# Second-half routing batches regrouped to 8, 16, 16 and 24 columns, with the schedule on VectorE, ScalarE, TensorE and GpSimd moved to match

A Trainium2 kernel in raw Bass, reviewed for correctness before it was run.

## The reference

~~~python
import numpy as np
import jax
import jax.numpy as jnp
def _softmax(x, axis=-1):
    return jax.nn.softmax(x, axis=axis)
def _gelu(x):
    return jax.nn.gelu(x, approximate=True)
def _silu(x):
    return jax.nn.silu(x)
def _sigmoid(x):
    return jax.nn.sigmoid(x)
def _layernorm(x, axis=-1, eps=1e-05):
    m = jnp.mean(x, axis=axis, keepdims=True)
    v = jnp.var(x, axis=axis, keepdims=True)
    return (x - m) / jnp.sqrt(v + eps)
def _scatter_add(tgt, idx, src, axis=0):
    return tgt.at[idx].add(src)
def _segment_sum(src, seg, n):
    return jax.ops.segment_sum(src, seg, n)
kernel_name = 'mk_metaformer_d1_conv_nhwc256_r2_9c6d52'
def setup_inputs(seed: int=0):
    np.random.seed(seed)
    _w = jnp.asarray
    def _rec_inputs():
        import jax
        import jax.numpy as jnp
        _gk = jax.random.key(seed)
        x = -0.0003929 + 0.9999 * jax.random.normal(jax.random.fold_in(_gk, 1), (1, 256, 64, 128), jnp.float32)
        return x
    x = _rec_inputs()
    def _L0_conv_setup():
        import jax, jax.numpy as jnp
        import numpy as np
        E = 128
        C = 64
        B, NP, NC = (1, 256, 64)
        def layernorm(x, w, b, eps=1e-05):
            m = jnp.mean(x, axis=-1, keepdims=True)
            v = jnp.mean(jnp.square(x - m), axis=-1, keepdims=True)
            return (x - m) * jax.lax.rsqrt(v + eps) * w + b
        key = jax.random.key(seed)
        ks = jax.random.split(key, 12)
        s = 0.02
        return {'z': jax.random.normal(ks[0], (B, NP, NC, E), jnp.float32), 'protein_pair': jax.random.normal(ks[1], (B, NP, NP, C), jnp.float32), 'compound_pair': jax.random.normal(ks[2], (B, NC, NC, C), jnp.float32), 'z_mask': jax.random.randint(ks[3], (B, NP, NC, 1), 0, 2).astype(jnp.float32), 'ln_w': jnp.ones((E,), jnp.float32), 'ln_b': jnp.zeros((E,), jnp.float32), 'lnc_w': jnp.ones((C,), jnp.float32), 'lnc_b': jnp.zeros((C,), jnp.float32), 'gate_w': jax.random.normal(ks[4], (E, C), jnp.float32) * s, 'gate_b': jnp.zeros((C,), jnp.float32), 'lin_w': jax.random.normal(ks[5], (E, C), jnp.float32) * s, 'lin_b': jnp.zeros((C,), jnp.float32), 'eg_w': jax.random.normal(ks[6], (E, E), jnp.float32) * s, 'eg_b': jnp.zeros((E,), jnp.float32), 'as_w': jax.random.normal(ks[7], (C, E), jnp.float32) * s, 'as_b': jnp.zeros((E,), jnp.float32)}
    _L0_conv_all = _L0_conv_setup()
    _L0_conv_in = {k: v for k, v in _L0_conv_all.items() if k in ('protein_pair', 'compound_pair', 'z_mask', 'ln_w', 'ln_b', 'lnc_w', 'lnc_b', 'gate_w', 'gate_b', 'lin_w', 'lin_b', 'eg_w', 'eg_b', 'as_w', 'as_b')}
    del _L0_conv_all
    def _L0_ffn_setup():
        import jax, jax.numpy as jnp
        import numpy as np
        TOP_K = 2
        LN_EPS = 1e-05
        key = jax.random.key(seed)
        ks = jax.random.split(key, 8)
        B, S, D, E, H = (16, 512, 128, 8, 512)
        x = jax.random.normal(ks[0], (B, S, D), dtype=jnp.float32)
        Wr = jax.random.normal(ks[1], (D, E), dtype=jnp.float32) * 0.1
        br = jnp.zeros((E,), dtype=jnp.float32)
        ln_g = jnp.ones((E, D), dtype=jnp.float32)
        ln_b = jnp.zeros((E, D), dtype=jnp.float32)
        W1 = jax.random.normal(ks[2], (E, D, H), dtype=jnp.float32) * (1.0 / np.sqrt(D))
        b1 = jnp.zeros((E, H), dtype=jnp.float32)
        W2 = jax.random.normal(ks[3], (E, H, D), dtype=jnp.float32) * (1.0 / np.sqrt(H))
        b2 = jnp.zeros((E, D), dtype=jnp.float32)
        return {'x': x, 'Wr': Wr, 'br': br, 'ln_g': ln_g, 'ln_b': ln_b, 'W1': W1, 'b1': b1, 'W2': W2, 'b2': b2}
    _L0_ffn_all = _L0_ffn_setup()
    _L0_ffn_in = {k: v for k, v in _L0_ffn_all.items() if k in ('Wr', 'br', 'ln_g', 'ln_b', 'W1', 'b1', 'W2', 'b2')}
    del _L0_ffn_all
    return {'x': x, 'L0_conv_protein_pair': _L0_conv_in['protein_pair'], 'L0_conv_compound_pair': _L0_conv_in['compound_pair'], 'L0_conv_z_mask': _L0_conv_in['z_mask'], 'L0_conv_ln_w': _L0_conv_in['ln_w'], 'L0_conv_ln_b': _L0_conv_in['ln_b'], 'L0_conv_lnc_w': _L0_conv_in['lnc_w'], 'L0_conv_lnc_b': _L0_conv_in['lnc_b'], 'L0_conv_gate_w': _L0_conv_in['gate_w'], 'L0_conv_gate_b': _L0_conv_in['gate_b'], 'L0_conv_lin_w': _L0_conv_in['lin_w'], 'L0_conv_lin_b': _L0_conv_in['lin_b'], 'L0_conv_eg_w': _L0_conv_in['eg_w'], 'L0_conv_eg_b': _L0_conv_in['eg_b'], 'L0_conv_as_w': _L0_conv_in['as_w'], 'L0_conv_as_b': _L0_conv_in['as_b'], 'L0_ffn_Wr': _L0_ffn_in['Wr'], 'L0_ffn_br': _L0_ffn_in['br'], 'L0_ffn_ln_g': _L0_ffn_in['ln_g'], 'L0_ffn_ln_b': _L0_ffn_in['ln_b'], 'L0_ffn_W1': _L0_ffn_in['W1'], 'L0_ffn_b1': _L0_ffn_in['b1'], 'L0_ffn_W2': _L0_ffn_in['W2'], 'L0_ffn_b2': _L0_ffn_in['b2']}
def reference(x, L0_conv_protein_pair, L0_conv_compound_pair, L0_conv_z_mask, L0_conv_ln_w, L0_conv_ln_b, L0_conv_lnc_w, L0_conv_lnc_b, L0_conv_gate_w, L0_conv_gate_b, L0_conv_lin_w, L0_conv_lin_b, L0_conv_eg_w, L0_conv_eg_b, L0_conv_as_w, L0_conv_as_b, L0_ffn_Wr, L0_ffn_br, L0_ffn_ln_g, L0_ffn_ln_b, L0_ffn_W1, L0_ffn_b1, L0_ffn_W2, L0_ffn_b2):
    import jax
    import jax.numpy as jnp
    def _L0_conv_ref(z, protein_pair, compound_pair, z_mask, ln_w, ln_b, lnc_w, lnc_b, gate_w, gate_b, lin_w, lin_b, eg_w, eg_b, as_w, as_b):
        import jax, jax.numpy as jnp
        import numpy as np
        E = 128
        C = 64
        B, NP, NC = (1, 256, 64)
        def layernorm(x, w, b, eps=1e-05):
            m = jnp.mean(x, axis=-1, keepdims=True)
            v = jnp.mean(jnp.square(x - m), axis=-1, keepdims=True)
            return (x - m) * jax.lax.rsqrt(v + eps) * w + b
        z = layernorm(z, ln_w, ln_b)
        ab = jax.nn.sigmoid(z @ gate_w + gate_b) * (z @ lin_w + lin_b) * z_mask
        g = jax.nn.sigmoid(z @ eg_w + eg_b)
        block1 = jnp.einsum('bikc,bkjc->bijc', protein_pair, ab)
        block2 = jnp.einsum('bikc,bjkc->bijc', ab, compound_pair)
        out = g * (layernorm(block1 + block2, lnc_w, lnc_b) @ as_w + as_b) * z_mask
        return out
    def _L0_ffn_ref(x, Wr, br, ln_g, ln_b, W1, b1, W2, b2):
        import jax, jax.numpy as jnp
        import numpy as np
        TOP_K = 2
        LN_EPS = 1e-05
        B, S, D = x.shape
        N = B * S
        xt = x.reshape(N, D)
        logits = xt @ Wr + br
        probs = jax.nn.softmax(logits, axis=-1)
        top_p, top_idx = jax.lax.top_k(probs, TOP_K)
        weights = top_p / top_p.sum(axis=-1, keepdims=True)
        mu = xt.mean(axis=-1, keepdims=True)
        var = ((xt - mu) ** 2).mean(axis=-1, keepdims=True)
        xn = (xt - mu) * jax.lax.rsqrt(var + LN_EPS)
        xe = xn[None, :, :] * ln_g[:, None, :] + ln_b[:, None, :]
        h = jax.nn.gelu(jnp.einsum('end,edh->enh', xe, W1) + b1[:, None, :], approximate=False)
        y = jnp.einsum('enh,ehd->end', h, W2) + b2[:, None, :]
        y_tok = jnp.transpose(y, (1, 0, 2))
        sel = jnp.take_along_axis(y_tok, top_idx[:, :, None], axis=1)
        out = (weights[:, :, None] * sel).sum(axis=1)
        return out.reshape(B, S, D)
    def _gn(v, G=32, eps=1e-05):
        B_, H_, W_, C_ = v.shape
        g = v.reshape(B_, H_, W_, G, C_ // G)
        m = jnp.mean(g, axis=(1, 2, 4), keepdims=True)
        s = jnp.var(g, axis=(1, 2, 4), keepdims=True)
        return ((g - m) / jnp.sqrt(s + eps)).reshape(v.shape)
    def _ln_c(v, eps=1e-06):
        m = jnp.mean(v, axis=-1, keepdims=True)
        s = jnp.var(v, axis=-1, keepdims=True)
        return (v - m) / jnp.sqrt(s + eps)
    def _ln_t(v, eps=1e-05):
        m = jnp.mean(v, axis=-1, keepdims=True)
        s = jnp.var(v, axis=-1, keepdims=True)
        return (v - m) / jnp.sqrt(s + eps)
    def _to_tokens(v):
        B_, H_, W_, C_ = v.shape
        return v.reshape(B_, H_ * W_, C_)
    def _from_tokens(t, like):
        return t.reshape(like.shape)
    x = x + _L0_conv_ref(_ln_c(x), L0_conv_protein_pair, L0_conv_compound_pair, L0_conv_z_mask, L0_conv_ln_w, L0_conv_ln_b, L0_conv_lnc_w, L0_conv_lnc_b, L0_conv_gate_w, L0_conv_gate_b, L0_conv_lin_w, L0_conv_lin_b, L0_conv_eg_w, L0_conv_eg_b, L0_conv_as_w, L0_conv_as_b)
    t = _to_tokens(x)
    t = t + _L0_ffn_ref(_ln_t(t), L0_ffn_Wr, L0_ffn_br, L0_ffn_ln_g, L0_ffn_ln_b, L0_ffn_W1, L0_ffn_b1, L0_ffn_W2, L0_ffn_b2)
    x = _from_tokens(t, x)
    return x
_drawn_inputs = setup_inputs
def setup_inputs(seed=0):
    import zlib
    import numpy as np
    out = dict(_drawn_inputs(seed))
    spreads = {'L0_conv_ln_w': (1.0, 0.2),
     'L0_conv_ln_b': (0.0, 0.361),
     'L0_conv_lnc_w': (1.0, 0.2),
     'L0_conv_lnc_b': (0.0, 0.434),
     'L0_conv_gate_b': (0.0, 0.506),
     'L0_conv_lin_b': (0.0, 0.1),
     'L0_conv_eg_b': (0.0, 0.429),
     'L0_conv_as_b': (0.0, 0.1),
     'L0_ffn_br': (0.0, 0.1),
     'L0_ffn_ln_g': (1.0, 0.2),
     'L0_ffn_ln_b': (0.0, 0.1),
     'L0_ffn_b1': (0.0, 0.1),
     'L0_ffn_b2': (0.0, 0.1)}
    factors = {}
    for name, (base, spread) in spreads.items():
        noise = np.random.default_rng([zlib.crc32(name.encode()), seed]).standard_normal(out[name].shape)
        drawn = base * np.exp(spread * noise) if base else spread * noise
        out[name] = jnp.asarray(drawn.astype(out[name].dtype))
    for name, factor in factors.items():
        out[name] = (out[name] * factor).astype(out[name].dtype)
    return out
~~~

## The kernel before

This version passed the check below.

Parts that the change does not touch are left out, as marked.

~~~python
import numpy as np
import concourse.bass as bass
from concourse import mybir
from contextlib import ExitStack
f32 = mybir.dt.float32
bf16 = mybir.dt.bfloat16
ALU = mybir.AluOpType
ACT = mybir.ActivationFunctionType
AX = mybir.AxisListType
P = 128
NP, NC, E, C = 256, 64, 128, 64
IC = NP // P
TG = 4
GROUPS = IC * NC // TG
GH = GROUPS // IC
NE, D, H = 8, 128, 512
HC = H // P
N = NP * NC
LISTS = 2
NG = LISTS * NE
HALVES = 2
TR = HALVES * P
CAP = N + TR
CT = CAP // TR
RING = 8
CUT = (N + (NE - 1) * (TR - 1)) // TR
TILES = LISTS * CUT
SCALE = 16.0
XB = 4
XLAG = 6
XRING = 12
PIECES = P // 8
BANKS = C // 4
ROW = D + 8
ROW2 = ROW + D
R1, RS, SH, WLO, WHI, TOK, POS = range(D, D + 7)
BATCHES = ((0, 0, 32), (0, 32, NC), (1, 0, 16), (1, 16, 32), (1, 32, 48), (1, 48, NC))
FIRST = 24
GR = 3
BIG = 3.0e38
f16 = mybir.dt.float16
i32 = mybir.dt.int32
u32 = mybir.dt.uint32
def by_step(count, stages, then={}):
    for n in range(count + max(lag for lag, _ in stages)):
        for lag, stage in stages:
            if 0 <= n - lag < count:
                stage(n - lag)
        for extra in then.get(n, ()):
            extra()
def two_lists(eng, stages, depth, before=None, always=None):
    longest = max(lag for lag, _ in stages)
    for second, low, high in ((0, 0, CUT), (1, CUT, TILES)):
        def step(n, u):
            if before:
# ... lines 56 to 68 left out
def build(nc, x, pp, cp, z_mask, ln_w, ln_b, lnc_w, lnc_b, gate_w, gate_b, lin_w, lin_b, eg_w, eg_b,
          as_w, as_b, Wr, br, ffn_g, ffn_b, W1, b1, W2, b2, out, g_dram, row_dram, row2_dram):
    with ExitStack() as ctx:
        def sb(name, shape, dt=f32):
            return ctx.enter_context(nc.sbuf_tensor(name, shape, dt))
        def sem(name):
            return ctx.enter_context(nc.semaphore(name))
        PPb = sb("PPb", [P, P, IC * C])
        AB = sb("AB", [P, IC, C, NC])
        ABT = sb("ABT", [P, C // 2, P])
        CPz = sb("CPz", [P, C, NC])
        PPc = PPb[:, :, :].rearrange("p a b -> p (a b)").rearrange("p (q i) -> p q i", q=IC * C)
        B = sb("B", [P, NC, C])
        CPraw = B
        rows = sb("rows", [P, NC, ROW])
        rowsf = rows[:, :, :].rearrange("p j r -> p (j r)")
        xr = rowsf[:, 0:XRING * TG * E].rearrange("p (s t e) -> p s t e", s=XRING, t=TG)
        PPs0 = rowsf[:, 6144:8192].rearrange("p (s i q) -> p s i q", s=2, i=8)
        NT = XB * TG
        xst = rowsf[:, 8192:8384].rearrange("p (s t v) -> p s t v", s=2, t=NT)
        xm = rowsf[:, 8384:8544].rearrange("p (s v t) -> p s v t", s=2, v=5)
        xvv, xrs, xsc, xsh = (rowsf[:, 8544 + 32 * k:8576 + 32 * k].rearrange("p (s t) -> p s t", s=2) for k in range(4))
        work = sb("work", [P, 5632])
        zh = work[:, 0:1024].rearrange("p (s t e) -> p s t e", s=2, t=TG)
        zT = work[:, 1024:2048].rearrange("p (s t e) -> p s t e", s=2, t=TG)
        x1T = work[:, 2048:3072].rearrange("p (s t e) -> p s t e", s=2, t=TG)
        sg = work[:, 2048:5120].rearrange("p (s t c) -> p s t c", s=4, t=TG)
        gr = work[:, 4096:5632].rearrange("p (s t e) -> p s t e", s=GR, t=TG)
        zB, zTB = (work[:, a:a + 512].rearrange("p (s e) -> p s e", s=2) for a in (0, 512))
        NB = NC - FIRST
        bst = work[:, 1024:1024 + 6 * NB].rearrange("p (j v) -> p j v", v=6)
        bm = work[:, 1264:1264 + 5 * NB].rearrange("p (v j) -> p v j", v=5)
        bvv, bq, brs, btmp = (work[:, 1464 + NB * k:1464 + NB * (k + 1)] for k in range(4))
        bsc, bsh = work[:, 3920:3984], work[:, 3984:4048]
        x1st = sb("x1st", [P, NC, 6])
        x1own = (work[:, 1024:1440], AB[:, :, :, :].rearrange("p h c j -> p (h c j)")[:, 6656:7072])
        x1ms = [a[:, 0:160].rearrange("p (v j) -> p v j", v=5) for a in x1own]
        x1vs, x1qs, x1rs, x1ts = ([a[:, 160 + 64 * k:224 + 64 * k] for a in x1own] for k in range(4))
        half = sb("half", [P, XB * TG])
        Mk = sb("Mk", [P, IC * NC])
        Wz = sb("Wz", [P, 2 * C + E])
        colv = sb("colv", [P, 8])
# ... lines 111 to 116 left out
        K8 = sb("K8", [P, NE])
        K8i = work[:, 5600:5608].bitcast(i32)
        ABTf = ABT[:, :, :].rearrange("p a i -> p (a i)")
        Lm, L2 = ABTf[:, 0:P], ABTf[0:C, P:2 * P]
# ... lines 121 to 125 left out
        L = work[:, 3072:3584].rearrange("p (j e) -> p j e", e=NE)
        M1, M2, S1, S2, DL, LT, PA, PB, PT, PU = range(10)
        idx = sb("idx", [P, NC], u32)
        tot = sb("tot", [P, NG], bf16)
        run = sb("run", [P, NG])
        IG = sb("IG", [P, NG])
        IGi = work[:, 5568:5568 + NG].bitcast(i32)
        tri = sb("tri", [P, P], bf16)
        allone = sb("allone", [P, P], bf16)
        meanw = sb("meanw", [P, P])
        pad, pad2 = work[:, 2048:2048 + HALVES * ROW], work[:, 2320:2320 + HALVES * ROW2]
        tokid = sb("tokid", [P, IC, NC], i32)
        tau = sb("tau", [P, 1])
        taui = work[:, 5608:5609].bitcast(i32)
        nti = work[:, 0:2 * NG].bitcast(i32).rearrange("p (v g) -> p v g", v=2)
        ntf = work[:, 64:64 + 3 * NG].rearrange("p (v g) -> p v g", v=3)
        below, ends_below = work[:, 128:128 + NG], work[:, 192:192 + NG]
        NQ = LISTS
        group, passed, Q = work[:, 256:256 + NQ], work[:, 264:264 + NQ], work[:, 272:272 + 2 * NQ]
        gbM = sb("gbM", [2 * NE, 2 * NE])
        TAIL, FSTEPS = 25, 15
        first_row = work[0:1, 1024:1024 + TILES].bitcast(i32)
        EFRONT = 3
        EROWS = TILES + EFRONT + RING
        experts = work[0:1, 1408:1408 + EROWS].bitcast(i32)
        class Choice:
            def __init__(self, nj, keep):
                self.eqs = work[:, 1024:1024 + NE * nj].rearrange("p (j e) -> p j e", e=NE)
                self.oh = work[:, 1280:1280 + NE * nj].rearrange("p (j e) -> p j e", e=NE)
                self.rank = work[:, 1024:1024 + NG * nj].rearrange("p (g j) -> p g j", g=NG)
                self.ohp = work[:, 1536:1536 + NG * nj // 2].bitcast(bf16).rearrange("p (g j) -> p g j", g=NG)
                self.keep = keep[:, 0:NG * nj // 2].bitcast(bf16).rearrange("p (g j) -> p g j", g=NG)
                self.m12 = work[:, 3584:3584 + 10 * nj].rearrange("p (v j) -> p v j", v=10)
                self.base = work[:, 3904:3904 + NG]
        flat = PPb[:, :, :].rearrange("p a b -> p (a b)")
        W1h = flat[:, 0:4096].bitcast(f16).rearrange("p (e r h) -> p e r h", e=NE, r=2)
        W2h = flat[:, 4096:8192].bitcast(f16).rearrange("p (e r k d) -> p e r k d", e=NE, r=2, k=HC)
        W1s = flat[:, 8192:12288].rearrange("p (e h) -> p e h", e=NE)
        W2s = flat[:, 12288:16384].rearrange("p (e k d) -> p e k d", e=NE, k=HC)
        b1b = CPz[:, :, :].rearrange("p c j -> p (c j)")
        ABf = AB[:, :, :, :].rearrange("p h c j -> p (h c j)")
        b2s = ABf[0:1, 0:NE * D]
        b2p = ABf[0:1, 1024:2560].bitcast(bf16).rearrange("p (r n) -> p r n", r=3)
        b23 = ABf[:, 2560:3072].bitcast(bf16)
        choices = {32: Choice(32, work[:, 1792:2048]), 16: Choice(16, ABf[:, 4480:4608])}
        gbn = ABf[0:2 * NE, 3072:3200]
        gbT = ABf[:, 3200:3216]
        Am = ABf[:, 3328:4352].rearrange("p (e m) -> p e m", e=NE)
        Hf = ABf[:, 0:2 * H].rearrange("p (b h) -> p b h", b=HALVES)
        Hp = ABf[:, 4608:6656].bitcast(f16).rearrange("p (s r h) -> p s r h", s=4, r=2)
        Bf = B[:, :, :].rearrange("p j c -> p (j c)")
        Rw = rowsf[:, 0:RING * HALVES * ROW2].rearrange("p (s b r) -> p s b r", s=RING, b=HALVES)
        xTp = Bf[:, 3200:3712].bitcast(f16).rearrange("p (s r t) -> p s r t", s=2, r=2)
        ps = [ctx.enter_context(nc.psum_tensor(f"ps{i}", [P, 512], f32)) for i in range(8)]
        S = {n: sem(n) for n in (
            "w_loaded w2_loaded mk_loaded v_setup p_setup t_setup cp_loaded cp_done "
            "pp_copied x_norm x_norm2 x_step x_shift x_scaled x_var x_rs zT_psum zT_copied proj_done sig_done ab_done "
            "abT_psum abT_copied blk_done blk_copied "
            "b_step b_var b_root b_ready b_norm bT_psum bT_copied as_done as_mul x1_done x1_var x1_root "
            "x1T_psum x1T_copied logit_psum logit_done "
            "tail w_given rank_psum keep_set tail_done "
            "table Q_done tbl_psum cnt_done tbl_done pads_out pad_set "
            "gbM_step f_step ft_setup gb_kept am_done w1_sum w1_high w2_high b3f_dma "
# ... lines 189 to 194 left out
        x_in = [sem(f"x_in{u}") for u in range(4)]
        scattered = [sem(f"scattered{b}") for b in range(len(BATCHES))]
        fw_loaded = sem("fw_loaded")
        h_psum, h_full, h_parts = ([sem(f"{name}{q}") for q in range(2)] for name in ("h_psum", "h_full", "h_parts"))
# ... lines 199 to 201 left out
        HB = (2, 3, 6, 7)
# ... lines 203 to 208 left out
        def _(sp):
            ppv = pp.rearrange("o (i h) (k g) c -> k (o h) i (g c)", h=IC, g=IC)
            def pp_piece(h, n, u):
                slots = PPs1 if h else PPs0
                sp.dma_start(slots[:, u, :, :], ppv[:, h, bass.ds(n * 8, 8), :]).then_inc(pp_in[h][u], 16)
            xg = x3.rearrange("h p (n t) e -> h p n (t e)", t=TG)
# ... lines 215 to 280 left out
            def load_tile(n, u, second):
                if not isinstance(n, int) or n >= RING:
                    sp.wait_ge(o_stored[u], (n // RING) * (16 * HALVES))
                if isinstance(n, int) and n == CUT:
                    for v in range(RING):
                        sp.wait_ge(o_stored[v], 16 * HALVES * len(range(v, CUT, RING)))
                table, width = (row2_dram, ROW2) if second else (row_dram, ROW)
                first = sp.value_load(first_row[:, bass.ds(n, 1)], min_val=0, max_val=NE * CT)
                sp.dma_start(Rw[:, u, :, 0:width], table[bass.ds(first * TR, TR), :].rearrange("(p b) r -> p b r", b=HALVES)).then_inc(r_loaded[u], 16)
            two_lists(sp, [(0, load_tile)], RING)
        @block.gpsimd
        def _(pool):
# ... lines 293 to 296 left out
            pool.iota(taui[:, :], pattern=[[1, 1]], base=0, channel_multiplier=1).then_inc(s.p_setup, 1)
            pool.iota(tokid[:, :, :], pattern=[[NC, IC], [1, NC]], base=0, channel_multiplier=IC * NC).then_inc(s.p_setup, 1)
            pool.memset(tri[:, :], 1.0).then_inc(s.p_setup, 1)
            pool.memset(allone[:, :], 1.0).then_inc(s.p_setup, 1)
# ... lines 301 to 323 left out
            for n in range(GROUPS):
                x_norms(n)
                if n % XB == 1 and n // XB + 1 < GROUPS // XB:
                    x_power(n // XB + 1)
            def set_keep(nj, n):
                keep = choices[nj].keep
                pool.memset(keep, 1.0).then_inc(s.keep_set, 1)
                pool.wait_ge(s.keep_set, 2 * n + 1)
                pool.memset(keep[:, :, 0:1], 0.0).then_inc(s.keep_set, 1)
            def scatter(b):
                _, j0, j1 = BATCHES[b]
                pool.wait_ge(s.tail_done, b + 1)
                for j in range(j0, j1):
                    pool.indirect_dma_start(row_dram, bass.IndirectOffsetOnAxis(ap=idx[:, j:j + 1], axis=0),
                                            rows[:, j, :], None).then_inc(scattered[b], 16)
            pool.wait_ge(s.blk_done, BANKS)
            set_keep(32, 0)
            scatter(0)
            scatter(1)
            pool.wait_ge(s.blk_done, 2 * BANKS)
            set_keep(16, 1)
            scatter(2)
            scatter(3)
            scatter(4)
            pool.wait_ge(s.tail_done, 6)
            pool.memset(pad, 0.0).then_inc(s.pad_set, 1)
            pool.memset(pad2, 0.0).then_inc(s.pad_set, 1)
            pool.wait_ge(s.pad_set, 2)
            for blank in (pad, pad2):
                pool.memset(blank.rearrange("p (b r) -> p b r", b=HALVES)[:, :, TOK:POS + 1].bitcast(i32), 1 << 20).then_inc(s.pad_set, 1)
            scatter(5)
            last_token = pool.to_reg(N - 1)
            last_row = pool.to_reg(NE * CAP - 1)
            def store_tile(n, u, second):
                for b in range(HALVES):
                    pool.wait_ge(y_done[b], n + 1)
                    pool.sem_inc(s.store_next, 1)
                    at = TOK if second else POS
                    pool.indirect_dma_start(out_rows if second else row2_dram,
                                            bass.IndirectOffsetOnAxis(ap=Rw[:, u, b, at:at + 1].bitcast(u32), axis=0),
                                            Rw[:, u, b, 0:D] if second else Rw[:, u, b, :], None,
                                            bounds_check=last_token if second else last_row, oob_is_err=False).then_inc(o_stored[u], 16)
            two_lists(pool, [(3, store_tile)], 1)
            for u in range(RING):
                pool.wait_ge(o_stored[u], 16 * HALVES * len(range(u, TILES, RING)))
        @block.scalar
        def _(act):
            col = lambda a: a.rearrange("(p o) -> p o", o=1)
            row = lambda a: a.rearrange("(o n) -> o n", o=1)
            with nc.allow_non_contiguous_dma(reason="vectors of weights"):
                act.dma_start(Mk[:, :].rearrange("p (h j) -> p h j", h=IC),
                              z_mask.rearrange("o (p h) j u -> p (o h) (j u)", p=P)).then_inc(s.mk_loaded, 16)
# ... lines 376 to 392 left out
            def pp_copy(h, m, u):
                slots = PPs1 if h else PPs0
                act.activation(PPc[:, :, bass.ds(m * 8, 8)], slots[:, u, :, :].rearrange("p i q -> p q i"), ACT.Copy).then_inc(s.pp_copied, 1)
            def pp_copy0(m):
# ... lines 397 to 425 left out
            by_step(GROUPS, [(0, zT_copy), (1, sig), (2, g_store), (1, other)])
            def weights(b):
                _, j0, j1 = BATCHES[b]
                act.wait_ge(s.tail, TAIL * b + 15)
                for at, scale in ((WLO, 1.0), (WHI, -1.0)):
                    a = act.activation(rows[:, j0:j1, at:at + 1].rearrange("p j o -> p (j o)"), choices[j1 - j0].m12[:, DL, :],
                                       ACT.Sigmoid, scale=scale)
                a.then_inc(s.w_given, 1)
            def b_root(h, k):
                act.wait_ge(s.b_var, 2 * h + k + 1)
                nj = NB if k else FIRST
                act.activation(bq[:, 0:nj], bvv[:, 0:nj], ACT.Sqrt).then_inc(s.b_root, 1)
            def x1_root(b):
                act.wait_ge(s.x1_var, b + 1)
                nj = BATCHES[b][2] - BATCHES[b][1]
                h = BATCHES[b][0]
                act.activation(x1qs[h][:, 0:2 * nj], x1vs[h][:, 0:2 * nj], ACT.Sqrt).then_inc(s.x1_root, 1)
            for h in range(IC):
                g0 = GH * h
# ... lines 445 to 448 left out
                for m in range(BANKS):
                    if h and m == 8:
                        weights(1)
                    act.wait_ge(s.blk_done, BANKS * h + m + 1)
                    if h == 0:
                        act.wait_ge(s.cp_done, 2)
                    kept = ps[2 + m % 4][:, :].rearrange("p (a x j) -> p a x j", a=2, x=4)[:, :, 0::3, :]
                    act.activation(B[:, :, 4 * m:4 * m + 4].rearrange("p j (a d) -> p a d j", a=2), kept, ACT.Copy).then_inc(s.blk_copied, 1)
                def norm_b(n):
                    act.wait_ge(s.b_ready, 2 * h + (1 if n < FIRST // TG else 2))
                    if n >= 2:
                        act.wait_ge(s.bT_psum, g0 + n - 1)
# ... lines 461 to 467 left out
                        act.wait_ge(s.as_done, g0 + n - 1)
                    act.activation(zTB[:, n % 2, :], ps[n % 2][:, 0:256], ACT.Copy).then_inc(s.bT_copied, 1)
                def x1T_copy(n):
                    act.wait_ge(s.x1T_psum, g0 + n + 1)
                    if n >= 2:
                        act.wait_ge(s.logit_psum, g0 + n - 1)
                    act.activation(x1T[:, n % 2, :, :].rearrange("p t e -> p (t e)"), ps[4 + n % 2][:, :], ACT.Copy).then_inc(s.x1T_copied, 1)
                def logit_copy(n):
                    act.wait_ge(s.logit_psum, g0 + n + 1)
                    act.activation(L[:, n * TG:(n + 1) * TG, :], ps[6][:, :].rearrange("p (t e) -> p t e", t=TG)[:, :, 0:NE],
                                   ACT.Copy).then_inc(s.logit_done, 1)
                def pp_copy1(n):
                    if h == 0:
                        act.wait_ge(pp_in[1][n % 2], 16 * (n // 2 + 1))
                        pp_copy(1, n, n % 2)
                b_root(h, 0)
                then = {4: [lambda: b_root(h, 1)]}
                if h:
                    then.update({7: [lambda: x1_root(2)], 11: [lambda: weights(2), lambda: x1_root(3)],
                                 15: [lambda: weights(3), lambda: x1_root(4)], 19: [lambda: weights(4), lambda: x1_root(5)]})
                else:
                    then.update({11: [lambda: x1_root(0)], 16: [lambda: weights(0)], 19: [lambda: x1_root(1)]})
                by_step(GH, [(7, logit_copy), (0, norm_b), (2, bT_copy), (5, x1T_copy), (2, pp_copy1)], then)
            weights(5)
            act.wait_ge(fw_loaded, 16 * NFW)
            act.wait_ge(s.ft_setup, 1)
            act.activation(gbT, ps[7][:, 0:2 * NE], ACT.Copy).then_inc(s.gb_kept, 1)
            act.wait_ge(s.gb_kept, 1)
            for e in range(NE):
                a = act.activation(Am[:, e, :], ident[:, :], ACT.Identity, bias=gbT[:, NE + e:NE + e + 1], scale=gbT[:, e:e + 1])
            a.then_inc(s.am_done, 1)
            for e in range(NE):
                a = act.activation(W2h[:, e, 0, :, :], W2s[:, e, :, :], ACT.Copy, scale=SCALE)
            a.then_inc(s.w2_high, 1)
            for e in range(NE):
                act.wait_ge(s.w1_sum, e + 1)
                act.activation(W1h[:, e, 0, :], W1s[:, e, :], ACT.Copy).then_inc(s.w1_high, 1)
            def xT_high(n, u, second):
# ... lines 506 to 509 left out
            def gelus(n, u, q):
# ... lines 511 to 517 left out
                act.activation(Hf[:, q, :], ps[HB[hs]][:, :], ACT.Gelu, scale=1.0 / SCALE).then_inc(h_full[q], 1)
            two_lists(act, [(1, xT_high), (2, lambda n, u, second: gelus(n, u, 0)), (2, lambda n, u, second: gelus(n, u, 1))], 2)
        @block.vector
        def _(dve):
# ... lines 522 to 610 left out
            def tail(i):
                i.then_inc(s.tail, 1)
                tails[0] += 1
                dve.wait_ge(s.tail, tails[0])
            def choose(b, parts=(0, 1, 2)):
                h, j0, j1 = BATCHES[b]
                nj = j1 - j0
                c = choices[nj]
                for part in parts:
                    (two_best, count, places)[part](b, h, j0, j1, nj, c)
            def two_best(b, h, j0, j1, nj, c):
                assert tails[0] == TAIL * b, tails
                over = lambda a, shape: a.rearrange("p (t o) -> p t o", o=1).broadcast_to(shape)
                k8 = K8[:, :].rearrange("p (o e) -> p o e", o=1).broadcast_to([P, nj, NE])
                bc = lambda a: over(a, [P, nj, NE])
                dve.wait_ge(s.logit_done, GH * h + j1 // TG)
                tail(dve.tensor_tensor(L[:, j0:j1, :], L[:, j0:j1, :], bc(rows[:, j0:j1, R1:R1 + 1].rearrange("p j o -> p (j o)")), ALU.mult))
# ... lines 628 to 631 left out
                    tail(dve.tensor_tensor(c.eqs, c.eqs, k8, ALU.mult))
                    tail(dve.tensor_reduce(c.m12[:, S1 + r, :], c.eqs, AX.X, ALU.max))
                    if r == 0:
                        tail(dve.tensor_tensor(c.oh, k8, bc(c.m12[:, S1, :]), ALU.is_equal))
                        tail(dve.scalar_tensor_tensor(L[:, j0:j1, :], c.oh, -BIG, L[:, j0:j1, :], ALU.mult, ALU.add))
                dve.tensor_tensor(c.m12[:, DL, :], c.m12[:, M2, :], c.m12[:, M1, :], ALU.subtract)
                dve.tensor_tensor(c.m12[:, PA, :], c.m12[:, S1, :], c.m12[:, S2, :], ALU.max)
                dve.tensor_tensor(c.m12[:, PB, :], c.m12[:, S1, :], c.m12[:, S2, :], ALU.min)
                tail(dve.tensor_tensor(c.m12[:, LT, :], c.m12[:, S1, :], c.m12[:, S2, :], ALU.is_gt))
                tail(dve.tensor_scalar(c.m12[:, LT, :], c.m12[:, LT, :], -2.0, 1.0, ALU.mult, ALU.add))
                tail(dve.tensor_tensor(c.m12[:, DL, :], c.m12[:, DL, :], c.m12[:, LT, :], ALU.mult))
            def count(b, h, j0, j1, nj, c):
                over = lambda a, shape: a.rearrange("p (t o) -> p t o", o=1).broadcast_to(shape)
                ej = [P, NE, nj]
                for r in range(LISTS):
                    i = dve.tensor_tensor(c.ohp[:, r * NE:(r + 1) * NE, :], c.m12[:, PA + r, :].rearrange("p (o j) -> p o j", o=1).broadcast_to(ej),
                                          over(K8[:, :], ej), ALU.is_equal)
                tail(i)
                dve.wait_ge(s.keep_set, 2 if nj == 32 else 4)
                fl = lambda a: a.rearrange("p g j -> p (g j)")
                tail(dve.tensor_tensor_scan(fl(c.rank), fl(c.keep), fl(c.ohp), 0.0, ALU.mult, ALU.add))
                tail(dve.tensor_copy(tot[:, :], c.rank[:, :, nj - 1:nj].rearrange("p g o -> p (g o)")))
                dve.tensor_scalar(c.base, IG[:, :], float(CAP), -1.0, ALU.mult, ALU.add)
            def places(b, h, j0, j1, nj, c):
                over = lambda a, shape: a.rearrange("p (t o) -> p t o", o=1).broadcast_to(shape)
                gj = [P, NG, nj]
                sh, dv = (rows[:, j0:j1, q:q + 1].rearrange("p j o -> p (j o)") for q in (SH, RS))
                tail(dve.tensor_tensor(sh, sh, dv, ALU.mult))
                dve.tensor_tensor(c.base, c.base, run[:, :], ALU.add)
                tail(dve.tensor_scalar(sh, sh, -1.0, 1.0, ALU.mult, ALU.add))
                dve.wait_ge(s.rank_psum, b + 1)
                if b == 0:
                    dve.memset(rows[:, :, POS + 1:], 0.0)
                dve.tensor_copy(rows[:, j0:j1, TOK:TOK + 1].rearrange("p j o -> p (j o)").bitcast(i32), tokid[:, h, j0:j1])
                dve.tensor_tensor(run[:, :], run[:, :], ps[7][:, 64:64 + NG], ALU.add)
                tail(dve.tensor_tensor(c.base, c.base, ps[7][:, 0:NG], ALU.add))
                tail(dve.tensor_tensor(c.rank, c.rank, over(c.base, gj), ALU.add))
# ... lines 669 to 698 left out
            def b_scales(h, k):
                j0, nj = (FIRST, NB) if k else (0, FIRST)
                mask = Mk[:, h * NC + j0:h * NC + j0 + nj]
                dve.wait_ge(s.b_root, 2 * h + k + 1)
                inverse(bvv[:, 0:nj], bq[:, 0:nj], brs[:, 0:nj], btmp[:, 0:nj])
                dve.tensor_tensor(bsc[:, j0:j0 + nj], brs[:, 0:nj], mask, ALU.mult)
                bstep(dve.scalar_tensor_tensor(btmp[:, 0:nj], bm[:, 1, 0:nj], -0.5, brs[:, 0:nj], ALU.mult, ALU.mult))
                dve.scalar_tensor_tensor(bsh[:, j0:j0 + nj], btmp[:, 0:nj], 1.0, mask, ALU.add, ALU.mult).then_inc(s.b_ready, 1)
            def x1_spread(b):
                h, j0, j1 = BATCHES[b]
                nj = j1 - j0
                m, v = x1ms[h][:, :, 0:nj], x1vs[h]
# ... lines 711 to 713 left out
            def x1_scales(b):
                h, j0, j1 = BATCHES[b]
                nj = j1 - j0
                r = x1rs[h][:, 0:2 * nj]
                dve.wait_ge(s.x1_root, b + 1)
                inverse(x1vs[h][:, 0:2 * nj], x1qs[h][:, 0:2 * nj], r, x1ts[h][:, 0:2 * nj])
                dve.tensor_scalar(rows[:, j0:j1, R1:RS + 1].rearrange("p t v -> p v t"),
                                  r.rearrange("p (v t) -> p v t", v=2), 1.0, None, ALU.mult)
                bstep(dve.tensor_scalar(rows[:, j0:j1, SH:SH + 1].rearrange("p t o -> p (t o)"), x1ms[h][:, 1, 0:nj], 0.5, None, ALU.mult))
            for h in range(IC):
                if h:
                    choose(1)
                dve.wait_ge(s.blk_copied, BANKS * (h + 1))
                if h == 0:
# ... lines 728 to 733 left out
                def gate_b(n):
# ... lines 735 to 738 left out
                    v = ps[2 + n % 2][:, :].rearrange("p (t e) -> p t e", t=TG)
                    dve.tensor_tensor(gr[:, g % GR, :, :], v, gr[:, g % GR, :, :], ALU.mult).then_inc(s.as_mul, 1)
                    dve.wait_ge(s.as_mul, g + 1)
                    if h:
                        dve.wait_ge(scattered[0 if n < 8 else 1], 16 * 32)
                    dve.tensor_tensor(rows[:, n * TG:(n + 1) * TG, 0:D], gr[:, g % GR, :, :], xk[:, g % 4, :, :], ALU.add).then_inc(s.x1_done, 1)
                    dve.wait_ge(s.x1_done, g + 1)
                    for t in range(TG):
                        i = dve.bn_stats(x1st[:, n * TG + t, :], rows[:, n * TG + t, 0:D])
                    bstep(i)
                    if n < 2:
                        b_stats(FIRST + 14 * n, FIRST + 14 * n + 14, FIRST)
                    if n == 2:
                        bstep(b_stats(FIRST + 28, NC, FIRST))
                        b_spread(NB)
                    if n == 3:
                        b_scales(h, 1)
                    if h:
                        b, k = 2 + n // 4, n % 4
                        if k == 3:
                            if b > 2:
                                choose(b - 1, (0,))
                            x1_spread(b)
                        elif k == 0 and b > 3:
                            choose(b - 2, (1,))
                        elif k == 1 and b > 2:
                            x1_scales(b - 1)
                        elif k == 2 and b > 3:
                            choose(b - 2, (2,))
                    elif n == 7:
                        x1_spread(0)
                    elif n == 9:
                        x1_scales(0)
                    elif n in (12, 13):
                        choose(0, (n - 12,))
                    elif n == 15:
                        choose(0, (2,))
                by_step(GH, [(0, gate_b)])
                if h:
                    choose(4, (1,))
                    x1_scales(5)
                    choose(4, (2,))
                else:
                    x1_spread(1)
                    x1_scales(1)
            choose(5)
            steps = [0]
            def step(i):
                i.then_inc(s.table, 1)
                steps[0] += 1
                dve.wait_ge(s.table, steps[0])
            NT_, ENDS, ONES = range(3)
            dve.tensor_copy(nti[:, 1, :], run[:, :]).then_inc(s.cnt_done, 1)
            dve.memset(ntf[:, ONES, :], 1.0)
            step(dve.tensor_scalar(ntf[:, NT_, :], run[:, :], float(TR - 1), None, ALU.add))
            dve.memset(ntf[:, ONES, NE:NE + 1], 0.0)
            step(dve.tensor_copy(nti[:, 0, :], ntf[:, NT_, :]))
            step(dve.tensor_scalar(nti[:, 0, :], nti[:, 0, :], TR.bit_length() - 1, None, ALU.arith_shift_right))
            step(dve.tensor_copy(ntf[:, NT_, :], nti[:, 0, :]))
            step(dve.tensor_tensor_scan(ntf[:, ENDS, :], ntf[:, ONES, :], ntf[:, NT_, :], 0.0, ALU.mult, ALU.add))
            bl = lambda a: a.rearrange("p (l g) -> p l g", l=LISTS)
            step(dve.tensor_tensor(below, ntf[:, ENDS, :], tau[:, :].broadcast_to([P, NG]), ALU.is_le))
            step(dve.tensor_tensor(ends_below, below, ntf[:, ENDS, :], ALU.mult))
# ... lines 802 to 811 left out
            def fstep(i):
                i.then_inc(s.f_step, 1)
                fs[0] += 1
                dve.wait_ge(s.f_step, fs[0])
            dve.memset(ABf[:, 2560:3072], 0.0).then_inc(s.b23_zero, 1)
            dve.wait_ge(fw_loaded, 16 * NFW)
            dve.wait_ge(s.w2_high, 1)
# ... lines 819 to 864 left out
        def _(pe):
# ... lines 866 to 905 left out
            pe.wait_ge(s.ab_done, GROUPS)
            def ranks(b):
                pe.wait_ge(s.tail, TAIL * b + 18)
                pe.matmul(ps[7][:, 0:NG], tri[:, :], tot[:, :], start=True, stop=True)
                pe.matmul(ps[7][:, 64:64 + NG], allone[:, :], tot[:, :], start=True, stop=True).then_inc(s.rank_psum, 1)
            for h in range(IC):
# ... lines 912 to 918 left out
                for m in range(BANKS):
                    if h and m == 8:
                        ranks(1)
                    if m >= 4:
                        pe.wait_ge(s.blk_copied, BANKS * h + m - 3)
# ... lines 924 to 953 left out
                        i = pe.matmul(ps[2 + n % 2][:, a * 256:(a + 1) * 256], zTB[:, n % 2, a * P:(a + 1) * P],
                                      asz[:, :, :].rearrange("p a e -> p (a e)"), start=True, stop=True)
                    i.then_inc(s.as_done, 1)
                def x1T_mm(n):
                    pe.wait_ge(s.x1_done, g0 + n + 1)
                    if n >= 2:
                        pe.wait_ge(s.x1T_copied, g0 + n - 1)
                    for t in range(TG):
                        i = pe.transpose(ps[4 + n % 2][:, t * P:(t + 1) * P], rows[:, n * TG + t, 0:D], ident[:, :])
                    i.then_inc(s.x1T_psum, 1)
                def logit(n):
                    pe.wait_ge(s.x1T_copied, g0 + n + 1)
                    if g0 + n:
                        pe.wait_ge(s.logit_done, g0 + n)
                    for t in range(TG):
                        i = pe.matmul(ps[6][:, t * P:(t + 1) * P], x1T[:, n % 2, t, :], WrI[:, :], start=True, stop=True)
                    i.then_inc(s.logit_psum, 1)
                if h:
                    then = {12: [lambda: ranks(2)], 16: [lambda: ranks(3)], 21: [lambda: ranks(4)]}
                else:
                    then = {17: [lambda: ranks(0)]}
                by_step(GH, [(1, bT), (3, as_mm), (4, x1T_mm), (6, logit)], then)
            ranks(5)
            pe.wait_ge(fw_loaded, 16 * NFW)
            pe.wait_ge(s.tail, TAIL * 5 + 22)
            pe.matmul(ps[7][:, 0:2 * NE], gbn, gbM[:, :], start=True, stop=True).then_inc(s.ft_setup, 1)
            pe.wait_ge(s.am_done, 1)
            for e in range(NE):
                if e >= 4:
                    pe.wait_ge(s.w1_sum, e - 3)
                pe.matmul(ps[e % 4][:, :], Am[:, e, :], W1s[:, e, :], start=True, stop=True).then_inc(s.ft_setup, 1)
            pe.wait_ge(s.Q_done, 1)
            for k in range(2 * NQ):
                i = pe.matmul(ps[6 + k // NQ][0:1, k % NQ * P:(k % NQ + 1) * P], Q[:, k:k + 1], ident[:, :], start=True, stop=True)
            i.then_inc(s.tbl_psum, 1)
            pe.wait_ge(s.f_step, FSTEPS)
            pe.wait_ge(s.b3f_dma, 48)
            pe.wait_ge(s.tbl_done, 1)
            def xT(n, u, second):
                if second:
                    pe.wait_ge(r_loaded[u], (n // RING) * 16 + 16)
                else:
                    pe.wait_ge(s.xn_done, n + 1)
                for b in range(HALVES):
                    i = pe.transpose(ps[u % 2][:, b * P:(b + 1) * P], Rw[:, u, b, ROW:ROW2], ident[:, :])
                i.then_inc(s.xT_psum, 1)
            PEQ = [mybir.EngineType.PE]
# ... lines 1001 to 1008 left out
            def up(n, u, q):
# ... lines 1010 to 1012 left out
                for k in range(2):
                    c = (2 * q + k) * P
                    w = lambda r: W1h[:, bass.ds(x_, 1), r, c:c + P].rearrange("p a m -> p (a m)")
                    o = ps[HB[hs]][:, k * TR:(k + 1) * TR]
                    pe.matmul(o, w(0), xTp[:, u % 2, 0, :], start=True, stop=False)
# ... lines 1018 to 1020 left out
            def down(n, u):
# ... lines 1022 to 1026 left out
                for k in range(HC):
                    if k % 2 == 0:
                        pe.wait_ge(h_parts[k // 2], n + 1)
                    hs = 2 * (u % 2) + k // 2
                    w = lambda r: W2h[:, bass.ds(x_, 1), r, k, :].rearrange("p a d -> p (a d)")
                    hk = lambda r, b: Hp[:, hs, r, k % 2 * TR + b * P:k % 2 * TR + (b + 1) * P]
                    for b in range(HALVES):
                        pe.matmul(ps[4 + b][:, 0:D], hk(0, b), w(0), start=False, stop=False)
# ... lines 1035 to 1044 left out
def kernel(**inputs):
# ... lines 1046 to 1049 left out
    for name in INS:
        a = np.ascontiguousarray(inputs[name])
        arrays["in_" + name] = a
        args.append(nc.dram_tensor("in_" + name, a.shape, f32, kind="ExternalInput").ap())
    out = nc.dram_tensor("out", (1, NP, NC, E), f32, kind="ExternalOutput").ap()
    g_dram = nc.dram_tensor("g_dram", (P, IC * NC * E), f32, kind="Internal").ap()
    row_dram = nc.dram_tensor("row_dram", (NE * CAP + TR, ROW), f32, kind="Internal").ap()
    row2_dram = nc.dram_tensor("row2_dram", (NE * CAP + TR, ROW2), f32, kind="Internal").ap()
# ... lines 1058 to 1060 left out
INS = ["x"] + ["L0_conv_" + n for n in "protein_pair compound_pair z_mask ln_w ln_b lnc_w lnc_b gate_w gate_b lin_w lin_b eg_w eg_b as_w as_b".split()] \
    + ["L0_ffn_" + n for n in "Wr br ln_g ln_b W1 b1 W2 b2".split()]
~~~

## The change

The change moves the batch boundaries of the second image half two groups earlier, from four batches of 16 columns to batches of 8, 16, 16 and 24. The statistics, expert choice, ranking and scatter of batches 2 and 3 then start sooner under the gating loop. New `Choice` layouts and keep masks are added for 8 and 24 columns. The schedules of `x1_root`, `weights`, `ranks` and the VectorE steps are shifted to suit, and the last batch's statistics are taken after the loop.

~~~diff
--- before.py
+++ after.py
@@ -33,9 +33,9 @@
 BANKS = C // 4
 ROW = D + 8
 ROW2 = ROW + D
 R1, RS, SH, WLO, WHI, TOK, POS = range(D, D + 7)
-BATCHES = ((0, 0, 32), (0, 32, NC), (1, 0, 16), (1, 16, 32), (1, 32, 48), (1, 48, NC))
+BATCHES = ((0, 0, 32), (0, 32, NC), (1, 0, 8), (1, 8, 24), (1, 24, 40), (1, 40, NC))
 FIRST = 24
 GR = 3
 BIG = 3.0e38
 f16 = mybir.dt.float16
@@ -166,9 +166,11 @@
         ABf = AB[:, :, :, :].rearrange("p h c j -> p (h c j)")
         b2s = ABf[0:1, 0:NE * D]
         b2p = ABf[0:1, 1024:2560].bitcast(bf16).rearrange("p (r n) -> p r n", r=3)
         b23 = ABf[:, 2560:3072].bitcast(bf16)
-        choices = {32: Choice(32, work[:, 1792:2048]), 16: Choice(16, ABf[:, 4480:4608])}
+        choices = {32: Choice(32, work[:, 1792:2048]), 16: Choice(16, ABf[:, 4480:4608]),
+                   8: Choice(8, ABf[:, 7072:7136]), 24: Choice(24, ABf[:, 7136:7328])}
+        kept = {32: 2, 8: 4, 16: 6, 24: 8}
         gbn = ABf[0:2 * NE, 3072:3200]
         gbT = ABf[:, 3200:3216]
         Am = ABf[:, 3328:4352].rearrange("p (e m) -> p e m", e=NE)
         Hf = ABf[:, 0:2 * H].rearrange("p (b h) -> p b h", b=HALVES)
@@ -340,9 +342,11 @@
             set_keep(32, 0)
             scatter(0)
             scatter(1)
             pool.wait_ge(s.blk_done, 2 * BANKS)
-            set_keep(16, 1)
+            set_keep(8, 1)
+            set_keep(16, 2)
+            set_keep(24, 3)
             scatter(2)
             scatter(3)
             scatter(4)
             pool.wait_ge(s.tail_done, 6)
@@ -482,10 +486,10 @@
                         pp_copy(1, n, n % 2)
                 b_root(h, 0)
                 then = {4: [lambda: b_root(h, 1)]}
                 if h:
-                    then.update({7: [lambda: x1_root(2)], 11: [lambda: weights(2), lambda: x1_root(3)],
-                                 15: [lambda: weights(3), lambda: x1_root(4)], 19: [lambda: weights(4), lambda: x1_root(5)]})
+                    then.update({5: [lambda: x1_root(2)], 9: [lambda: weights(2), lambda: x1_root(3)],
+                                 13: [lambda: weights(3), lambda: x1_root(4)], 17: [lambda: weights(4)], 19: [lambda: x1_root(5)]})
                 else:
                     then.update({11: [lambda: x1_root(0)], 16: [lambda: weights(0)], 19: [lambda: x1_root(1)]})
                 by_step(GH, [(7, logit_copy), (0, norm_b), (2, bT_copy), (5, x1T_copy), (2, pp_copy1)], then)
             weights(5)
@@ -646,9 +650,9 @@
                 for r in range(LISTS):
                     i = dve.tensor_tensor(c.ohp[:, r * NE:(r + 1) * NE, :], c.m12[:, PA + r, :].rearrange("p (o j) -> p o j", o=1).broadcast_to(ej),
                                           over(K8[:, :], ej), ALU.is_equal)
                 tail(i)
-                dve.wait_ge(s.keep_set, 2 if nj == 32 else 4)
+                dve.wait_ge(s.keep_set, kept[nj])
                 fl = lambda a: a.rearrange("p g j -> p (g j)")
                 tail(dve.tensor_tensor_scan(fl(c.rank), fl(c.keep), fl(c.ohp), 0.0, ALU.mult, ALU.add))
                 tail(dve.tensor_copy(tot[:, :], c.rank[:, :, nj - 1:nj].rearrange("p g o -> p (g o)")))
                 dve.tensor_scalar(c.base, IG[:, :], float(CAP), -1.0, ALU.mult, ALU.add)
@@ -753,13 +757,14 @@
                         b_spread(NB)
                     if n == 3:
                         b_scales(h, 1)
                     if h:
-                        b, k = 2 + n // 4, n % 4
+                        b, k = 2 + (n + 2) // 4, (n + 2) % 4
                         if k == 3:
                             if b > 2:
                                 choose(b - 1, (0,))
-                            x1_spread(b)
+                            if b < 5:
+                                x1_spread(b)
                         elif k == 0 and b > 3:
                             choose(b - 2, (1,))
                         elif k == 1 and b > 2:
                             x1_scales(b - 1)
@@ -774,11 +779,11 @@
                     elif n == 15:
                         choose(0, (2,))
                 by_step(GH, [(0, gate_b)])
                 if h:
-                    choose(4, (1,))
+                    x1_spread(5)
+                    choose(4, (2,))
                     x1_scales(5)
-                    choose(4, (2,))
                 else:
                     x1_spread(1)
                     x1_scales(1)
             choose(5)
@@ -968,9 +973,9 @@
                     for t in range(TG):
                         i = pe.matmul(ps[6][:, t * P:(t + 1) * P], x1T[:, n % 2, t, :], WrI[:, :], start=True, stop=True)
                     i.then_inc(s.logit_psum, 1)
                 if h:
-                    then = {12: [lambda: ranks(2)], 16: [lambda: ranks(3)], 21: [lambda: ranks(4)]}
+                    then = {10: [lambda: ranks(2)], 14: [lambda: ranks(3)], 18: [lambda: ranks(4)]}
                 else:
                     then = {17: [lambda: ranks(0)]}
                 by_step(GH, [(1, bT), (3, as_mm), (4, x1T_mm), (6, logit)], then)
             ranks(5)
~~~

## The check

The check is the build for the chip, then a run in the instruction-level simulator with its race detector on. The run must end, and the outputs must be finite and agree with the reference within bounds. The ways it can end:

A. it passes
B. a data race: two accesses to the same memory (SBUF, PSUM or DRAM) that nothing orders, a PSUM bank conflict among them
C. a semaphore race: a wait that different increments can meet, or an increment or clear that is not ordered with a wait and can change what the wait sees
D. deadlock or hang: instructions wait on each other for ever, whether the build finds the cycle, the simulator stops, or the run times out
E. NaN or inf turns up in an output or on the way
F. wrong values: finite, but they differ from the reference by more than the check allows
G. a read of memory that was never written or still holds another tile's data, or an access out of bounds
H. the build refuses the kernel: no space, an operand or instruction that the hardware rules do not allow, or a check of the builder such as low-precision accumulation
I. the chip stops the program with an error

## The review, before the run

**VectorE schedule (least trust).** `GROUPS` = 2·64/4 = 32 and `GH` = 16, so `by_step(GH, [(0, gate_b)])` runs n = 0..15. With `b, k = 2 + (n + 2) // 4, (n + 2) % 4` and h = 1, the trips are:

- n=1: b=2, k=3, `x1_spread(2)`. Columns 0..7 are groups 0 and 1, so this is in time.
- n=3: `x1_scales(2)`.
- n=5: `choose(2,(0,))`, `x1_spread(3)` (groups 2..5 done).
- n=6, 7, 8: `choose(2,(1,))`, `x1_scales(3)`, `choose(2,(2,))`.
- n=9: `choose(3,(0,))`, `x1_spread(4)` (groups 6..9 done).
- n=10, 11, 12: `choose(3,(1,))`, `x1_scales(4)`, `choose(3,(2,))`.
- n=13: b=5, k=3, `choose(4,(0,))`. `if b < 5` skips the spread.
- n=14: b=6, k=0, `choose(4,(1,))`.
- n=15: b=6, k=1. The branch `elif k == 1 and b > 2: x1_scales(b - 1)` has no upper bound, so it calls `x1_scales(5)`.

`x1_scales(5)` begins with `dve.wait_ge(s.x1_root, b + 1)`, a wait for 6. The sixth increment comes from `x1_root(5)` on ScalarE, which first runs `act.wait_ge(s.x1_var, b + 1)`, also 6. The calls to `x1_spread` so far are batches 0 and 1 in h=0 and 2, 3, 4 in h=1, which is five.

The sixth, `x1_spread(5)`, stands after the loop in the same VectorE stream, behind the blocked wait. VectorE therefore waits for ScalarE and ScalarE waits for VectorE. The second `x1_scales(5)` after the loop confirms that the in-loop call was not meant. The old mapping stopped at b=5, k=3, so it never reached this branch with b=6. The body of `x1_spread` that raises `x1_var` is not shown; one increment per call is what the waits of `b + 1` imply.

**Earlier waits in h=1, traced for an earlier stop.**

- `choose(2,(0,))` at n=5 waits `logit_done` 18. That is `logit_copy(1)` at ScalarE step 8, whose inputs need only earlier gates.
- `x1_scales(3)` at n=7 needs ScalarE step 9, where `weights(2)` waits for tail 65 from n=5. This can be met.
- `ranks(2)` at TensorE step 10 needs tail 68 from n=6, and VectorE reads it at n=8. `ranks(3)` at step 14 needs n=10 and serves n=12. Both can be met.
- `choose(4,(0,))` at n=13 needs `logit_copy(9)` at ScalarE step 16. This can be met.
- `assert tails[0] == TAIL * b` holds: each batch finishes part 2 before the next batch's part 0.

**Keep masks.** `set_keep` runs with n = 0..3, so its inner waits are 1, 3, 5, 7 and the totals 2, 4, 6, 8. These agree with `kept = {32: 2, 8: 4, 16: 6, 24: 8}`. The name `kept` in the ScalarE function is a local there and does not disturb the closure used in `count`.

**Space.** `ABf` holds 8192 words. The new masks need 8·8 = 64 words (7072:7136) and 8·24 = 192 words (7136:7328). They lie past `x1own[1]` (6656:7072) and clear of the other views shown. GpSimd waits `blk_done` 2·`BANKS` before writing them, so the matmul reads of `AB` are over. Apart from the masks, all `Choice` views for 8 and 24 columns fit inside those for 32.

**Reuse of `work`.** `bst`, `bm` and the `bvv` group (1024:1624) are last used by `b_scales(h, 1)` at n=3. The choice now starts at n=5, still later on the same engine and behind its own waits for `as_mul` and `x1_done` in the trips between. Batch 2's `DL` (3616:3624) is overlaid by batch 3's `S1` at n=9. By then VectorE has waited at n=7 for an `x1_root` that ScalarE issues after `weights(2)`.

**x1 statistics.** `x1vs[1]` and `x1qs[1]` keep the order spread, root, scales for batches 2 to 4.

**Numerics.** Per-token arithmetic is unchanged. Rank order depends on the batches and, inside a batch, on partition and column.

Chances: A 2%, B 2%, C 1%, D 92%, E 0.5%, F 1%, G 0.5%, H 1%, I 0%.

Forecast: D

## The result

The version deadlocked.

~~~text
DeadlockException: Deadlock detected!
simulate(): machine quiescent with 35 timeline(s) still parked — deadlock:
  core 0 I-2045: parked on SemWait { wait: SyncWait { sync_type: semaphore, id: 145, ant_name: Some("tail_done"), wait_mode: sem_ge_imm, wait_value: Some(5), wait_reg: None }, receive_overhead_ns: 8 }
  core 0 I-341: parked on SemWait { wait: SyncWait { sync_type: semaphore, id: 152, ant_name: Some("pad_set"), wait_mode: sem_ge_imm, wait_value: Some(4), wait_reg: None }, receive_overhead_ns: 0 }
  core 0 I-3460: parked on SemWait { wait: SyncWait { sync_type: semaphore, id: 135, ant_name: Some("x1_var"), wait_mode: sem_ge_imm, wait_value: Some(6), wait_reg: None }, receive_overhead_ns: 8 }
  core 0 I-3462: parked on DeviceAcquire { device: Engine { engine: Activation, component: WAIT_STAGE }, role: OTHER, parts: DeviceParts { mask: 65535, mode: 0 } }
  core 0 I-3464: parked on DeviceAcquire { device: Engine { engine: Activation, component: WAIT_STAGE }, role: OTHER, parts: DeviceParts { mask: 65535, mode: 0 } }
  core 0 I-5676: parked on SemWait { wait: SyncWait { sync_type: semaphore, id: 136, ant_name: Some("x1_root"), wait_mode: sem_ge_imm, wait_value: Some(6), wait_reg: None }, receive_overhead_ns: 7 }
  core 0 I-5678: parked on DeviceAcquire { device: Engine { engine: DVE, component: WAIT_STAGE }, role: OTHER, parts: DeviceParts { mask: 65535, mode: 0 } }
  core 0 I-5680: parked on DeviceAcquire { device: Engine { engine: DVE, component: WAIT_STAGE }, role: OTHER, parts: DeviceParts { mask: 65535, mode: 0 } }
  core 0 I-5682: parked on DeviceAcquire { device: Engine { engine: DVE, component: WAIT_STAGE }, role: OTHER, parts: DeviceParts { mask: 65535, mode: 0 } }
  core 0 I-5684: parked on DeviceAcquire { device: Engine { engine: DVE, component: WAIT_STAGE }, role: OTHER, parts: DeviceParts { mask: 65535, mode: 0 } }
  core 0 I-5685: parked on DeviceAcquire { device: Engine { engine: DVE, component: WAIT_STAGE }, role: OTHER, parts: DeviceParts { mask: 65535, mode: 0 } }
  core 0 I-5687: parked on DeviceAcquire { device: Engine { engine: DVE, component: WAIT_STAGE }, role: OTHER, parts: DeviceParts { mask: 65535, mode: 0 } }
  core 0 I-5688: parked on DeviceAcquire { device: Engine { engine: DVE, component: WAIT_STAGE }, role: OTHER, parts: DeviceParts { mask: 65535, mode: 0 } }
  core 0 I-5689: parked on DeviceAcquire { device: Engine { engine: DVE, component: WAIT_STAGE }, role: OTHER, parts: DeviceParts { mask: 65535, mode: 0 } }
  core 0 I-5696: parked on DeviceAcq
~~~

## The repair

A later version passed the same check. Against the failing version:

~~~diff
--- before.py
+++ after.py
@@ -760,19 +760,19 @@
                     if h:
                         b, k = 2 + (n + 2) // 4, (n + 2) % 4
                         if k == 3:
                             if b > 2:
                                 choose(b - 1, (0,))
                             if b < 5:
                                 x1_spread(b)
                         elif k == 0 and b > 3:
                             choose(b - 2, (1,))
-                        elif k == 1 and b > 2:
+                        elif k == 1 and 2 < b < 6:
                             x1_scales(b - 1)
                         elif k == 2 and b > 3:
                             choose(b - 2, (2,))
                     elif n == 7:
                         x1_spread(0)
                     elif n == 9:
                         x1_scales(0)
                     elif n in (12, 13):
                         choose(0, (n - 12,))
~~~

## Why

The fault is in the VectorE dispatch inside `gate_b`, where the new index mapping meets a branch with no upper bound:

- `b, k = 2 + (n + 2) // 4, (n + 2) % 4`
- `elif k == 1 and b > 2:` followed by `x1_scales(b - 1)`

`GH` is 16, so n runs from 0 to 15. At n = 15 in the second half, n + 2 = 17, which gives b = 2 + 4 = 6 and k = 1. The branch is taken and calls `x1_scales(5)`. The old mapping `2 + n // 4, n % 4` ended at b = 5, k = 3, so b never became 6 and the missing bound did no harm.

The code order on the two engines is as follows.

- **VectorE:** the n = 15 trip calls `x1_scales(5)`, which waits at `dve.wait_ge(s.x1_root, b + 1)`, a value of 6. After the loop come `x1_spread(5)`, `choose(4, (2,))` and the second `x1_scales(5)`.
- **ScalarE:** `x1_root(5)`, in the list for step 19, first waits at `act.wait_ge(s.x1_var, b + 1)`, also 6. Only then does its `Sqrt` raise `x1_root` for the sixth time.

Spreads made before the blocked wait are batches 0 and 1 in the first half and 2, 3 and 4 at n = 1, 5 and 9. At n = 13 the line `if b < 5:` skips the spread of batch 5. If each spread raises `x1_var` once, it stands at 5.

So VectorE waits for ScalarE to raise `x1_root` to 6. ScalarE waits for `x1_var` to reach 6, and the only call left that can raise it stands behind VectorE's own wait. Neither can move.

The tool's message fits this. It shows one wait on `x1_var` with value 6 and one on `x1_root` with value 6, with further Activation and DVE instructions queued behind. The wait on `tail_done` with value 5 matches `scatter(4)`, since `choose(4, (2,))` stands after the stuck point. GpSimd fills the pads only after `scatter(4)`, so `pad_set` cannot reach 4. Those two are consequences.

The same lines show that the in-loop call is the stuck one. At the second `x1_scales(5)`, `x1_spread(5)` would already have run, and `choose(4, (2,))` would have finished batch 4. The `x1_var` and `tail_done` waits would then not still be parked.

The repair changes one line, to `elif k == 1 and 2 < b < 6:`. At n = 15, b = 6 now fails the test, and no other branch takes k = 1, so the trip does nothing more. VectorE leaves the loop, `x1_spread(5)` raises `x1_var`, ScalarE computes the root, and the one remaining `x1_scales(5)` finds it. The bound still admits b = 3, 4 and 5, which are the calls for batches 2, 3 and 4. It removes the cause rather than silencing the check.

The new `BATCHES`, the `Choice` layouts, the `kept` table, the keep masks and the moved steps for `x1_root`, `weights` and `ranks` are untouched by the repair, and that version passed. None of them is at fault.

The body of `x1_spread` is partly left out, so its single increment of `x1_var` is inferred from the waits. The message is cut off, so not all 35 parked timelines can be read, and the engine of the `pad_set` wait is not shown.

## On a chip

The fault would hang a chip too: the two waits are real semaphore waits in the VectorE and ScalarE streams, and no instruction that could still run raises either semaphore. The Trainium skill's page "Debugging Trainium Hangs" names an unsatisfiable set of semaphore waits as a cause of kernel hangs, and says an execute that outlives the limit ends in a timeout. No chip run is shown.

## The review in hindsight

The review was right in cause and letter. The deciding step was writing out the trips of the new mapping to its last value, which gave "n=15: b=6, k=1" and with it a call that the old mapping could not reach. It then counted the spreads in code order, found five, and placed the sixth behind the blocked wait in the same stream. That closed the cycle with ScalarE.

It also said openly that the body of `x1_spread` is not shown and that one increment per call is inferred. The parked waits on `x1_var` and `x1_root`, both with value 6, agree with that inference.

Its tracing of the earlier waits in the second half supported the claim that n = 15 is the first stop. The message bears this out, since the only `x1_root` wait it shows is for 6. The checks of masks, space and reuse are borne out by the passing version, which keeps those lines. No real flaw stands out.

## What to carry to other kernels

When a change shifts the index from which a dispatch chain derives its batch and phase, tabulate every trip through the last one and test each branch against it. A branch with only a lower bound can be safe solely because the old index stopped short. When work is moved from a loop to after it, check that every step that depends on it has moved too: an engine that waits on a result whose producer needs a later instruction of the same stream never resumes.
